# Startup scheduling of a fused layernorm, attention and FFN kernel: DMA order on the sync queue and key-row fills on GpSimd

A Trainium2 kernel in raw Bass, reviewed for correctness before it was run.

## The reference

~~~python
import numpy as np
import jax
import jax.numpy as jnp
def _softmax(x, axis=-1):
    return jax.nn.softmax(x, axis=axis)
def _gelu(x):
    return jax.nn.gelu(x, approximate=True)
def _silu(x):
    return jax.nn.silu(x)
def _sigmoid(x):
    return jax.nn.sigmoid(x)
def _layernorm(x, axis=-1, eps=1e-05):
    m = jnp.mean(x, axis=axis, keepdims=True)
    v = jnp.var(x, axis=axis, keepdims=True)
    return (x - m) / jnp.sqrt(v + eps)
def _scatter_add(tgt, idx, src, axis=0):
    return tgt.at[idx].add(src)
def _segment_sum(src, seg, n):
    return jax.ops.segment_sum(src, seg, n)
kernel_name = 'mk_prb_d1_jaxref_r8_45b23d'
def setup_inputs(seed: int=0):
    np.random.seed(seed)
    _w = jnp.asarray
    def _L0_attn_setup():
        import jax, jax.numpy as jnp
        import numpy as np
        B, T, C, H = (2, 256, 256, 16)
        D = C // H
        def _rope(x):
            t = x.shape[-2]
            d = x.shape[-1]
            freqs = jnp.arange(0, d, 2, dtype=jnp.float32) / d
            angles = jnp.arange(t, dtype=jnp.float32)[:, None] * freqs[None, :]
            emb = jnp.concatenate([jnp.sin(angles), jnp.cos(angles)], axis=-1)
            return x * emb
        key = jax.random.key(seed)
        k0, k1, k2, k3, k4 = jax.random.split(key, 5)
        s = 1.0 / np.sqrt(C)
        x = jax.random.normal(k0, (B, T, C), dtype=jnp.float32)
        qkv_w = jax.random.normal(k1, (3 * C, C), dtype=jnp.float32) * s
        qkv_b = jax.random.normal(k2, (3 * C,), dtype=jnp.float32) * s
        out_w = jax.random.normal(k3, (C, C), dtype=jnp.float32) * s
        out_b = jax.random.normal(k4, (C,), dtype=jnp.float32) * s
        return {'x': x, 'qkv_w': qkv_w, 'qkv_b': qkv_b, 'out_w': out_w, 'out_b': out_b}
    _L0_attn_in = _L0_attn_setup()
    def _L0_ffn_setup():
        import jax, jax.numpy as jnp
        import numpy as np
        BLOCK_SIZE = 32
        HIDDEN_SIZE = 256
        MLP_DIM = 2048
        NVFP4_LUT = jnp.array([0.0, 0.5, 1.0, 1.5, 2.0, 3.0, 4.0, 6.0, 0.0, -0.5, -1.0, -1.5, -2.0, -3.0, -4.0, -6.0], dtype=jnp.float32)
        def dequant_nvfp4(W_packed, scales, block=BLOCK_SIZE):
            N = W_packed.shape[0]
            low = W_packed & 15
            high = W_packed >> 4 & 15
            idx = jnp.stack([low, high], axis=-1).reshape(N, -1)
            vals = NVFP4_LUT[idx]
            K = vals.shape[1]
            vals = vals.reshape(N, K // block, block) * scales[:, :, None]
            return vals.reshape(N, K)
        key = jax.random.key(seed)
        ks = jax.random.split(key, 7)
        x = jax.random.normal(ks[0], (4, 32, HIDDEN_SIZE), dtype=jnp.float32)
        gate_W_packed = jax.random.randint(ks[1], (MLP_DIM, HIDDEN_SIZE // 2), 0, 32, dtype=jnp.int32)
        gate_scales = jax.random.uniform(ks[2], (MLP_DIM, HIDDEN_SIZE // BLOCK_SIZE), dtype=jnp.float32) * 0.1 + 0.001
        up_W_packed = jax.random.randint(ks[3], (MLP_DIM, HIDDEN_SIZE // 2), 0, 32, dtype=jnp.int32)
        up_scales = jax.random.uniform(ks[4], (MLP_DIM, HIDDEN_SIZE // BLOCK_SIZE), dtype=jnp.float32) * 0.1 + 0.001
        down_W_packed = jax.random.randint(ks[5], (HIDDEN_SIZE, MLP_DIM // 2), 0, 32, dtype=jnp.int32)
        down_scales = jax.random.uniform(ks[6], (HIDDEN_SIZE, MLP_DIM // BLOCK_SIZE), dtype=jnp.float32) * 0.1 + 0.001
        return {'x': x, 'gate_W_packed': gate_W_packed, 'gate_scales': gate_scales, 'up_W_packed': up_W_packed, 'up_scales': up_scales, 'down_W_packed': down_W_packed, 'down_scales': down_scales}
    _L0_ffn_in = _L0_ffn_setup()
    _d = {'L0_attn_x': _L0_attn_in['x'], 'L0_attn_qkv_w': _L0_attn_in['qkv_w'], 'L0_attn_qkv_b': _L0_attn_in['qkv_b'], 'L0_attn_out_w': _L0_attn_in['out_w'], 'L0_attn_out_b': _L0_attn_in['out_b'], 'L0_ffn_gate_W_packed': _L0_ffn_in['gate_W_packed'], 'L0_ffn_gate_scales': _L0_ffn_in['gate_scales'], 'L0_ffn_up_W_packed': _L0_ffn_in['up_W_packed'], 'L0_ffn_up_scales': _L0_ffn_in['up_scales'], 'L0_ffn_down_W_packed': _L0_ffn_in['down_W_packed'], 'L0_ffn_down_scales': _L0_ffn_in['down_scales']}
    _x0 = _d['L0_attn_x']
    _d['L0_attn_x'] = jax.random.normal(jax.random.fold_in(jax.random.key(seed), 1), (16, 256, 256), dtype=_x0.dtype)
    del _x0
    return _d
def reference(L0_attn_x, L0_attn_qkv_w, L0_attn_qkv_b, L0_attn_out_w, L0_attn_out_b, L0_ffn_gate_W_packed, L0_ffn_gate_scales, L0_ffn_up_W_packed, L0_ffn_up_scales, L0_ffn_down_W_packed, L0_ffn_down_scales):
    def _L0_attn_ref(x, qkv_w, qkv_b, out_w, out_b):
        import jax, jax.numpy as jnp
        import numpy as np
        B, T, C, H = (2, 256, 256, 16)
        D = C // H
        def _rope(x):
            t = x.shape[-2]
            d = x.shape[-1]
            freqs = jnp.arange(0, d, 2, dtype=jnp.float32) / d
            angles = jnp.arange(t, dtype=jnp.float32)[:, None] * freqs[None, :]
            emb = jnp.concatenate([jnp.sin(angles), jnp.cos(angles)], axis=-1)
            return x * emb
        b, t, c = x.shape
        qkv = x @ qkv_w.T + qkv_b
        qkv = qkv.reshape(b, t, 3, H, D)
        q = jnp.transpose(qkv[:, :, 0], (0, 2, 1, 3))
        k = jnp.transpose(qkv[:, :, 1], (0, 2, 1, 3))
        v = jnp.transpose(qkv[:, :, 2], (0, 2, 1, 3))
        q = _rope(q)
        k = _rope(k)
        scores = jnp.einsum('bhqd,bhkd->bhqk', q, k) / np.sqrt(D)
        causal = jnp.tril(jnp.ones((t, t), dtype=bool))
        scores = jnp.where(causal, scores, -jnp.inf)
        attn = jax.nn.softmax(scores, axis=-1)
        out = jnp.einsum('bhqk,bhkd->bqhd', attn, v).reshape(b, t, c)
        return out @ out_w.T + out_b
    def _L0_ffn_ref(x, gate_W_packed, gate_scales, up_W_packed, up_scales, down_W_packed, down_scales):
        import jax, jax.numpy as jnp
        import numpy as np
        BLOCK_SIZE = 32
        HIDDEN_SIZE = 256
        MLP_DIM = 2048
        NVFP4_LUT = jnp.array([0.0, 0.5, 1.0, 1.5, 2.0, 3.0, 4.0, 6.0, 0.0, -0.5, -1.0, -1.5, -2.0, -3.0, -4.0, -6.0], dtype=jnp.float32)
        def dequant_nvfp4(W_packed, scales, block=BLOCK_SIZE):
            N = W_packed.shape[0]
            low = W_packed & 15
            high = W_packed >> 4 & 15
            idx = jnp.stack([low, high], axis=-1).reshape(N, -1)
            vals = NVFP4_LUT[idx]
            K = vals.shape[1]
            vals = vals.reshape(N, K // block, block) * scales[:, :, None]
            return vals.reshape(N, K)
        B, S, H = x.shape
        xt = x.reshape(B * S, H)
        Wg = dequant_nvfp4(gate_W_packed, gate_scales)
        Wu = dequant_nvfp4(up_W_packed, up_scales)
        Wd = dequant_nvfp4(down_W_packed, down_scales)
        gate = jnp.einsum('th,nh->tn', xt, Wg)
        up = jnp.einsum('th,nh->tn', xt, Wu)
        gelu = jnp.tanh(0.7978845608028654 * (gate + 0.044715 * gate ** 3)) * gate * 0.5 + gate * 0.5
        inter = gelu * up
        out = jnp.einsum('tn,hn->th', inter, Wd)
        return out.reshape(B, S, H)
    x = L0_attn_x
    xn = _layernorm(x, axis=-1)
    x = x + _L0_attn_ref(xn, L0_attn_qkv_w, L0_attn_qkv_b, L0_attn_out_w, L0_attn_out_b) + _L0_ffn_ref(xn, L0_ffn_gate_W_packed, L0_ffn_gate_scales, L0_ffn_up_W_packed, L0_ffn_up_scales, L0_ffn_down_W_packed, L0_ffn_down_scales)
    return x
_drawn_inputs = setup_inputs
def setup_inputs(seed=0):
    import zlib
    import numpy as np
    out = dict(_drawn_inputs(seed))
    spreads = {}
    factors = {'L0_attn_qkv_w': 4.573, 'L0_attn_qkv_b': 8.0, 'L0_attn_out_w': 4.071, 'L0_attn_out_b': 8.0}
    for name, (base, spread) in spreads.items():
        noise = np.random.default_rng([zlib.crc32(name.encode()), seed]).standard_normal(out[name].shape)
        drawn = base * np.exp(spread * noise) if base else spread * noise
        out[name] = jnp.asarray(drawn.astype(out[name].dtype))
    for name, factor in factors.items():
        out[name] = (out[name] * factor).astype(out[name].dtype)
    return out
~~~

## The kernel before

This version passed the check below.

Parts that the change does not touch are left out, as marked.

~~~python
from contextlib import ExitStack
import numpy as np
import concourse.bass as bass
from concourse import mybir
F32 = mybir.dt.float32
F16 = mybir.dt.float16
BF16 = mybir.dt.bfloat16
I32 = mybir.dt.int32
ALU = mybir.AluOpType
ACT = mybir.ActivationFunctionType
P = 128
B, T, C, H = 16, 256, 256, 16
D = C // H
NTOK = B * T
HID = 2048
BLOCK = 32
EPS = 1e-5
WS = 16.0
CODE = 2.0 ** 14
NEG = -1e30
TWO_ONES = float(np.ones(2, np.float16).view(np.float32)[0])
HP = 20
VW = (H - 1) * HP + 32
HEADS = 4
GROUPS = H // HEADS
FILLS = 3
SLICES = 16
NW = 3 * HID
SW = NW // SLICES
CH = 512
SUB = CH // P
NTILES = HID // P
def build(nc, x, qkv_wT, qkv_b, v_b, out_wT, out_b, codes, scales, emb, mask_q, mask_k, id_f32, id_f16, id_bf16, out):
    ctx = ExitStack()
    with ctx:
        def sb(name, shape, dt):
            return ctx.enter_context(nc.sbuf_tensor(name, shape, dt))
        def sem(name):
            return ctx.enter_context(nc.semaphore(name))
        xT = sb("xT", [P, 2, 2, NTOK], F16)
        attT = sb("attT", [P, 2, 2, NTOK], F16)
        W = sb("W", [P, 2, 2, NW], F16)
        wqkv = sb("wqkv", [P, 2, 2, 3 * C], F16)
        wo = sb("wo", [P, 2, 2, C], F16)
        qs = sb("qs", [P, 2, H, T], F16)
        ks = sb("ks", [P, 2, H, T], F16)
        pT = sb("pT", [P, 2, FILLS, 512], F32)
        V = sb("V", [P, 2, 2, VW], F32)
        qk = sb("qk", [P, 4, T], F32)
        qk16 = sb("qk16", [P, 4, 2, T], F16)
        xs = sb("xs", [P, 2, C], F32)
        xn = sb("xn", [P, 2, C], F32)
        x16 = sb("x16", [P, 2, 2, C], F16)
        oT = sb("oT", [P, 2, 512], F32)
        att = sb("att", [P, 2, C], F32)
        att16 = sb("att16", [P, 2, 2, C], F16)
        emb_sb = sb("emb_sb", [P, T], F32)
        mask_q_sb = sb("mask_q_sb", [P, T], F32)
        mask_k_sb = sb("mask_k_sb", [P, 512], BF16)
        idf = sb("idf", [P, P], F32)
        idh = sb("idh", [P, P], F16)
        idb = sb("idb", [P, P], BF16)
        vb = sb("vb", [P, C], F32)
        qb = sb("qb", [P, 4], F32)
        qb16 = sb("qb16", [P, 4], F32)
        stats = sb("stats", [P, 2, 6], F32)
        moments = sb("moments", [P, 2, 2], F32)
        vareps = sb("vareps", [P, 2], F32)
        rstd = sb("rstd", [P, 2], F32)
        half = sb("half", [P, 2], F32)
        mx = sb("mx", [P, 2, H], F32)
        sh16 = sb("sh16", [P, 2, 2, H], F16)
        shT = sb("shT", [2 * H, T], F16)
        rden = sb("rden", [P, 2, H], F32)
        code = sb("code", [P, SW], I32)
        scale = sb("scale", [P, SW], F32)
        all_scales = sb("all_scales", [P, P // 16 * NW // P], F32)
        sign = sb("sign", [P, 2, SW], I32)
        wbits = sb("wbits", [P, 2, SW], I32)
        wstage = pT[:, :, :, :].rearrange("p a b c -> p (a b c)")
        wqkv_in = wstage[:, 0:6 * C].rearrange("p (a n) -> p a n", a=2)
        wo_in = wstage[:, 6 * C:8 * C].rearrange("p (a n) -> p a n", a=2)
        qs_f = qs[:, :, :, :].rearrange("p a h t -> p (a h t)")
        ks_f = ks[:, :, :, :].rearrange("p a h t -> p (a h t)").bitcast(F32)
        gel = qs_f[:, 0:2048].bitcast(F32).rearrange("p (b n) -> p b n", b=2)
        inter = qs_f[:, 2048:4096].bitcast(F32).rearrange("p (b n) -> p b n", b=2)
        inter16 = ks_f[:, 0:1024].bitcast(F16).rearrange("p (b s n) -> p b s n", b=2, s=2)
        ob = ks_f[:, 1024:1024 + C]
        xres = ks_f[:, 2048:4096].rearrange("p (b s c) -> p b s c", b=2, s=SUB)
        res = qs_f[:, 4096:8192].bitcast(F32).rearrange("p (b s c) -> p b s c", b=2, s=SUB)
        bank = [ctx.enter_context(nc.psum_tensor(f"bank{n}", [P, 512], F32)) for n in range(8)]
        bX, bO, bP, bPV = bank[0], bank[1], bank[2], bank[3]
        bA, bB = bank[4:6], bank[6:8]
        bX16 = bX[:, :].bitcast(F16)
        bO16 = bO[:, :].bitcast(F16)
        bG, bU, bOut = [bA[0], bB[0]], [bA[1], bB[1]], [bX, bP]
        ws_scales = nc.dram_tensor("ws_scales", [P // 16, NW], F32).ap()
        stack = nc.dram_tensor("stack", [2, 2, 2, D, H, T], F16).ap()
        const_in, id_in, wts_in, x_in, codes_in = sem("const_in"), sem("id_in"), sem("wts_in"), sem("x_in"), sem("codes_in")
        stack_out = sem("stack_out")
        scales_in, scales_ready, scales_out = sem("scales_in"), sem("scales_ready"), sem("scales_out")
        stack_in = [[sem(f"stack_in{v}{hf}") for hf in range(2)] for v in range(2)]
        shift_in, ob_in = sem("shift_in"), sem("ob_in")
        xres_in = [sem("xres_in0"), sem("xres_in1")]
        out_done = [sem("out_done0"), sem("out_done1")]
        qs_filled, ks_filled, half_ready, v_zero, v_ones, w_high, w_low = (
            sem("qs_filled"), sem("ks_filled"), sem("half_ready"), sem("v_zero"), sem("v_ones"), sem("w_high"), sem("w_low"))
        stats_done, moments_ready, eps_added, rstd_ready = (
            sem("stats_done"), sem("moments_ready"), sem("eps_added"), sem("rstd_ready"))
        xn_ready, x_high, x_low, xT_ready, xT_kept = (
            sem("xn_ready"), sem("x_high"), sem("x_low"), sem("xT_ready"), sem("xT_kept"))
        proj_ready, rope_done, qk_high, qk_low = sem("proj_ready"), sem("rope_done"), sem("qk_high"), sem("qk_low")
        v_ready, v_kept = sem("v_ready"), sem("v_kept")
        scores_ready, max_taken, shift_split = sem("scores_ready"), sem("max_taken"), sem("shift_split")
        shT_ready, shT_kept, rows_zeroed = sem("shT_ready"), sem("shT_kept"), sem("rows_zeroed")
        shifted_ready, exp_done, pv_done, oT_kept = (
            sem("shifted_ready"), sem("exp_done"), sem("pv_done"), sem("oT_kept"))
        o_ready, rden_ready, o_taken, att_high, att_low = (
            sem("o_ready"), sem("rden_ready"), sem("o_taken"), sem("att_high"), sem("att_low"))
        attT_ready, attT_kept = sem("attT_ready"), sem("attT_kept")
        bits_step, bits_ready, wf_ready, wf_high, wf_low = (
            sem("bits_step"), sem("bits_ready"), sem("wf_ready"), sem("wf_high"), sem("wf_low"))
        gate_ready, up_ready, gelu_done, inter_ready, inter_high, inter_low = (
            sem("gate_ready"), sem("up_ready"), sem("gelu_done"), sem("inter_ready"), sem("inter_high"), sem("inter_low"))
        down_done, acc_taken, xres_ready = (
            sem("down_done"), sem("acc_taken"), sem("xres_ready"))
        block = ctx.enter_context(nc.Block())
        FIRST, LOOP, LAST = -4, (3, 11), B + 1
        def pipeline(eng, step):
            def fixed(i):
                step(i, i % 2, lambda lag: 0 <= i + lag < B)
            for i in range(FIRST, LOOP[0]):
                fixed(i)
            with eng.Fori(0, (LOOP[1] - LOOP[0]) // 2) as j:
                for u in (0, 1):
                    step(j * 2 + (LOOP[0] + u), (LOOP[0] + u) % 2, lambda lag: True)
            for i in range(LOOP[1], LAST):
                fixed(i)
        def wait_apart(eng, semaphore, value):
            if not isinstance(value, int):
                value = eng.to_reg(value)
                eng.wait_ge(semaphore, 1)
            eng.wait_ge(semaphore, value)
        def early(i, lag, n):
            return isinstance(i, int) and i + lag < n
        @block.sync
        def _(sp):
            def load_x(b):
                sp.dma_start(xs[:, :, :], x[bass.ds(b * 2, 2)].rearrange("a p c -> p a c")).then_inc(x_in, 16)
            load_x(0)
            sp.dma_start(idh[:, :], id_f16).then_inc(id_in, 16)
            for dst, src in ((qb, qkv_b), (emb_sb, emb), (mask_q_sb, mask_q), (mask_k_sb, mask_k),
                             (idf, id_f32), (idb, id_bf16)):
                sp.dma_start(dst[:, :], src).then_inc(const_in, 16)
            sp.dma_start(vb[:, :], v_b.partition_broadcast(P)).then_inc(const_in, 16)
            def load_stack(b, v, hf):
                if not early(b, 0, 2):
                    sp.wait_ge(shifted_ready, (b - 2) * (GROUPS * FILLS) + 6 * (hf + 1))
                hs = slice(8 * hf, 8 * hf + 8)
                q0 = stack[v, 0, :, :, hs, :]
                k0 = stack[v, 1, :, :, hs, :]
                n = 8 * T
                src = bass.AP(q0.tensor, q0.offset, [[0, 2], [H * T, 2 * D], [1, n]])
                sp.dma_start(qs[0:4 * D, v, hs, :].rearrange("p h t -> p (h t)"), src).then_inc(stack_in[v][hf], 16)
                for part in range(2):
                    src = bass.AP(k0.tensor, k0.offset + part * D * H * T, [[0, 2], [H * T, D], [1, n]])
                    dst = ks[2 * part * D:2 * (part + 1) * D, v, hs, :].rearrange("p h t -> p (h t)")
                    sp.dma_start(dst, src).then_inc(stack_in[v][hf], 16)
            def step(i, u, live):
                if isinstance(i, int) and i == -1:
                    sp.wait_ge(scales_ready, 1)
                    sp.dma_start(ws_scales.rearrange("a (b n) -> (a b) n", b=16), all_scales[:, :])\
                      .then_inc(scales_out, 16)
                if live(-1):
                    sp.wait_ge(shT_kept, i)
                    for part in range(2):
                        r = 4 * D + part
                        sp.dma_start(qs[r:r + 1, 1 - u, :, :], shT[part * H:(part + 1) * H, :]).then_inc(shift_in, 16)
                if live(0) and not early(i, 0, 1):
                    load_stack(i, u, 1)
                if live(4) and not early(i, 0, 1):
                    sp.wait_ge(xn_ready, i + 4)
                    load_x(i + 4)
                if live(0):
                    if not early(i, 0, 1):
                        sp.wait_ge(bits_step, i)
                        sp.wait_ge(wf_ready, i)
                    sp.dma_start(code[:, :], codes[:, bass.ds(i * SW, SW)]).then_inc(codes_in, 16)
                    if early(i, 0, 1):
                        sp.wait_ge(scales_out, 16)
                    s0 = ws_scales[:, bass.ds(i * SW, SW)]
                    src = bass.AP(s0.tensor, s0.offset, [[NW, P // 16], [0, 16], [1, SW]])
                    sp.dma_start(scale[:, :], src).then_inc(codes_in, 16)
                if live(1):
                    sp.wait_ge(stack_out, (i + 2) * 128)
                    load_stack(i + 1, 1 - u, 0)
                    if early(i, 1, 1):
                        load_stack(0, 0, 1)
                if early(i, 0, 0):
                    sp.wait_ge(xn_ready, i + 5)
                    load_x(i + 5)
                if live(2):
                    b = i + 2
                    sp.wait_ge(qk_high, b + 1)
                    if not early(i, 2, 2):
                        for hf in range(2):
                            sp.wait_ge(stack_in[u][hf], i * 24 + (48 - 24 * u))
                    for part in range(2):
                        if part == 1:
                            sp.wait_ge(qk_low, b + 1)
                        for f in range(4):
                            h0 = 8 * (f % 2)
                            dst = stack[u, f // 2, part].rearrange("d h t -> h d t")[h0:h0 + 8]
                            sp.dma_start(dst, qk16[:, f, part, :]).then_inc(stack_out, 16)
            pipeline(sp, step)
            sp.wait_ge(pv_done, B * GROUPS)
            sp.dma_start(ob, out_b.partition_broadcast(P)).then_inc(ob_in, 16)
            xc = x.rearrange("(k s) p c -> k p s c", s=SUB)
            oc = out.rearrange("(k s) p c -> k p s c", s=SUB)
            for k in range(2):
                sp.dma_start(xres[:, k], xc[k]).then_inc(xres_in[k], 16)
            def store(k, u):
                sp.wait_ge(acc_taken, (k + 1) * 2)
                sp.dma_start(oc[k] if isinstance(k, int) else oc[bass.ds(k, 1)].rearrange("k p s c -> p (k s) c"),
                             res[:, u]).then_inc(out_done[u], 16)
            with sp.Fori(0, NTOK // CH // 2 - 1) as j:
                for u in range(2):
                    store(j * 2 + u, u)
                    sp.dma_start(xres[:, u], xc[bass.ds(j * 2 + (2 + u), 1)].rearrange("k p s c -> p (k s) c"))\
                      .then_inc(xres_in[u], 16)
            for u in range(2):
                store(NTOK // CH - 2 + u, u)
            for u in range(2):
                sp.wait_ge(out_done[u], NTOK // CH // 2 * 16)
        @block.gpsimd
        def _(pool):
            nc.gpsimd.memset(half[:, :], -0.5).then_inc(half_ready, 1)
            pool.wait_ge(half_ready, 1)
            nc.gpsimd.memset(V[:, :, :, :], 0.0).then_inc(v_zero, 1)
            pool.wait_ge(v_zero, 1)
            def fill_keys(v, n):
                nc.gpsimd.memset(ks[64:128, v, :, :].bitcast(F32), 0.0).then_inc(ks_filled, 1)
                pool.wait_ge(ks_filled, n - 1)
                nc.gpsimd.memset(ks[64:66, v, :, :].bitcast(F32), TWO_ONES).then_inc(ks_filled, 1)
                pool.wait_ge(ks_filled, n)
            def zero_rows(i, u, hf, before):
                pool.wait_ge(*before)
                wait_apart(pool, shifted_ready, (i - 1) * (GROUPS * FILLS) + 6 * (hf + 1))
                nc.gpsimd.memset(qs[64:66, 1 - u, 8 * hf:8 * hf + 8, :].bitcast(F32), 0.0).then_inc(rows_zeroed, 1)
                pool.wait_ge(rows_zeroed, (i - 1) * 2 + hf + 1)
            def x_rstd(i):
                b = i + 4
                wait_apart(pool, moments_ready, b + 1)
                nc.gpsimd.tensor_scalar(vareps[:, :], moments[:, :, 1], EPS, None, ALU.add).then_inc(eps_added, 1)
                pool.wait_ge(eps_added, b + 1)
                if not early(i, 4, 1):
                    pool.wait_ge(xn_ready, b)
                nc.gpsimd.tensor_tensor(rstd[:, :], vareps[:, :], half[:, :], ALU.pow).then_inc(rstd_ready, 1)
            def x_lo(i):
                pool.wait_ge(x_high, i + 5)
                nc.gpsimd.tensor_tensor(x16[:, :, 1, :], xn[:, :, :], x16[:, :, 0, :], ALU.subtract).then_inc(x_low, 1)
            def att_lo(i, qt):
                pool.wait_ge(att_high, (i - 2) * 2 + qt + 1)
                nc.gpsimd.tensor_tensor(att16[:, qt, 1, :], att[:, qt, :], att16[:, qt, 0, :], ALU.subtract)\
                    .then_inc(att_low, 1)
            def step(i, u, live):
                if live(-1):
                    pool.wait_ge(bits_step, i)
                    nc.gpsimd.tensor_tensor(wbits[:, :, :], wbits[:, :, :], sign[:, :, :], ALU.add)\
                        .then_inc(bits_ready, 1)
                    pool.wait_ge(codes_in, i * 32)
                    pool.wait_ge(bits_ready, i)
                    val = wbits[:, :, :].bitcast(F16).rearrange("p a (n e) -> p a n e", e=2)[:, :, :, 0]
                    sc = scale[:, :].unsqueeze(1).broadcast_to([P, 2, SW])
                    nc.gpsimd.tensor_tensor(wbits[:, :, :].bitcast(F32), val, sc, ALU.mult).then_inc(wf_ready, 1)
                if live(2):
                    b = i + 2
                    pool.wait_ge(qk_high, b + 1)
                    if not early(i, 2, 1):
                        pool.wait_ge(stack_out, b * 128)
                    nc.gpsimd.tensor_tensor(qk16[:, :, 1, :], qk[:, :, :], qk16[:, :, 0, :], ALU.subtract)\
                        .then_inc(qk_low, 1)
                if live(4) and not live(0):
                    x_rstd(i)
                    x_lo(i)
                    if early(i, 4, 2):
                        pool.wait_ge(x_low, i + 5)
                        fill_keys(i + 4, 2 * (i + 5))
                if live(1) and not early(i, 1, 2):
                    zero_rows(i, u, 0, (qk_low, i + 3) if live(2) else (wf_ready, i))
                if live(-2):
                    att_lo(i, 0)
                if live(0) and live(4):
                    x_rstd(i)
                if live(-2):
                    att_lo(i, 1)
                if live(-1):
                    pool.wait_ge(wf_high, i)
                    o = bass.ds((i - 1) * SW, SW)
                    nc.gpsimd.tensor_tensor(W[:, :, 1, o], wbits[:, :, :].bitcast(F32), W[:, :, 0, o], ALU.subtract)\
                        .then_inc(wf_low, 1)
                if live(0) and live(4):
                    x_lo(i)
                if live(1) and not early(i, 1, 2):
                    zero_rows(i, u, 1, (x_low, i + 5) if live(4) else (wf_low, i))
            pipeline(pool, step)
            for qt in range(2):
                att_lo(B + 1, qt)
            pool.wait_ge(ob_in, 16)
            def residual(k, u):
                pool.wait_ge(xres_in[u], (k // 2 + 1) * 16 if isinstance(k, int) else (k + 1) * 16)
                nc.gpsimd.tensor_tensor(xres[:, u], xres[:, u], ob.unsqueeze(1).broadcast_to([P, SUB, C]), ALU.add)\
                    .then_inc(xres_ready, 1)
            with pool.Fori(0, NTOK // CH // 2) as j:
                for u in range(2):
                    residual(j + 0, u)
        @block.scalar
        def _(act):
            act.dma_start(wqkv_in, qkv_wT).then_inc(wts_in, 16)
            act.dma_start(wo_in, out_wT).then_inc(wts_in, 16)
            act.dma_start(all_scales[:, :], scales.rearrange("a (b n) -> (a b) n", b=16)).then_inc(scales_in, 16)
            def exps(i, first, last):
                b = i - 1
                for m in range(first, last):
                    g, f = m // FILLS, m % FILLS
                    if f == 0:
                        if g < 2 and early(i, -1, 1):
                            act.wait_ge(w_low, 3)
                        else:
                            act.wait_ge(pv_done, b * GROUPS + g - 1)
                    act.wait_ge(shifted_ready, b * (GROUPS * FILLS) + m + 1)
                    nc.scalar.activation(pT[:, g % 2, f, :], bB[m % 2][:, :], ACT.Exp, scale=D ** -0.5)\
                        .then_inc(exp_done, 1)
            def keep_o(b, hf):
                act.wait_ge(pv_done, b * GROUPS + 2 * hf + 2)
                if not early(b, 0, 1):
                    act.wait_ge(o_ready, b * 2)
                nc.scalar.activation(oT[:, hf, :], bPV[:, :], ACT.Copy).then_inc(oT_kept, 1)
            def x_hi(i):
                b = i + 4
                act.wait_ge(xn_ready, b + 1)
                if not early(i, 4, 1):
                    act.wait_ge(xT_ready, b)
                nc.scalar.activation(x16[:, :, 0, :], xn[:, :, :], ACT.Copy).then_inc(x_high, 1)
            def att_hi(i, qt):
                b = i - 2
                act.wait_ge(o_taken, b * 2 + qt + 1)
                if not early(i, -2, 1):
                    act.wait_ge(attT_ready, b)
                nc.scalar.activation(att16[:, qt, 0, :], att[:, qt, :], ACT.Copy).then_inc(att_high, 1)
            def keep_attT(i):
                act.wait_ge(attT_ready, i - 1)
                nc.scalar.activation(attT[:, :, :, bass.ds((i - 2) * T, T)].rearrange("p a s t -> p (a s) t"),
                                     bO16.rearrange("p (a t) -> p a t", a=4), ACT.Copy).then_inc(attT_kept, 1)
            def step(i, u, live):
                if isinstance(i, int) and i == FIRST + 1:
                    act.wait_ge(wts_in, 32)
                    nc.scalar.activation(wqkv[:, :, 0, :], wqkv_in, ACT.Copy, scale=WS).then_inc(w_high, 1)
                    nc.scalar.activation(wo[:, :, 0, :], wo_in, ACT.Copy, scale=WS).then_inc(w_high, 1)
                if live(-2):
                    keep_o(i - 2, 1)
                if live(-1):
                    exps(i, 0, 1)
                if live(3):
                    b = i + 3
                    act.wait_ge(xT_ready, b + 1)
                    nc.scalar.activation(xT[:, :, :, bass.ds(b * T, T)].rearrange("p a s t -> p (a s) t"),
                                         bX16.rearrange("p (a t) -> p a t", a=4), ACT.Copy).then_inc(xT_kept, 1)
                if live(-1):
                    exps(i, 1, 3)
                if live(2):
                    b = i + 2
                    act.wait_ge(rope_done, (b + 1) * 2)
                    if not early(i, 2, 1):
                        act.wait_ge(stack_out, b * 128)
                    nc.scalar.activation(qk16[:, :, 0, :], qk[:, :, :], ACT.Copy).then_inc(qk_high, 1)
                if live(4) and not live(0):
                    x_hi(i)
                if live(-1):
                    exps(i, 3, 4)
                    act.wait_ge(wf_ready, i)
                    nc.scalar.activation(W[:, :, 0, bass.ds((i - 1) * SW, SW)], wbits[:, :, :].bitcast(F32), ACT.Copy)\
                        .then_inc(wf_high, 1)
                    exps(i, 4, 6)
                if live(-2):
                    att_hi(i, 0)
                if live(-1):
                    exps(i, 6, 7)
                    keep_o(i - 1, 0)
                    exps(i, 7, 9)
                if live(-2):
                    att_hi(i, 1)
                if live(-1):
                    exps(i, 9, 10)
                if live(0) and live(4):
                    x_hi(i)
                if live(-1):
                    exps(i, 10, 12)
                if live(-2):
                    keep_attT(i)
                if live(0):
                    act.wait_ge(shT_ready, i + 1)
                    if not early(i, 0, 1):
                        act.wait_ge(shift_in, i * 32)
                    nc.scalar.activation(shT[:, :], bX16[0:2 * H, 0:T], ACT.Copy).then_inc(shT_kept, 1)
            pipeline(act, step)
            def mlp(n, v):
                act.wait_ge(gate_ready, n + 1)
                if not (isinstance(n, int) and n < 2):
                    act.wait_ge(inter_ready, n - 1)
                nc.scalar.activation(gel[:, v], bG[v][:, :], ACT.Gelu_apprx_tanh, scale=1.0 / WS).then_inc(gelu_done, 1)
                act.wait_ge(inter_ready, n + 1)
                if not (isinstance(n, int) and n < 2):
                    act.wait_ge(down_done, n - 1)
                nc.scalar.activation(inter16[:, v, 0, :], inter[:, v, :], ACT.Copy).then_inc(inter_high, 1)
            keep_o(B - 1, 1)
            mlp(0, 0)
            att_hi(B + 1, 0)
            mlp(1, 1)
            att_hi(B + 1, 1)
            mlp(2, 0)
            mlp(3, 1)
            keep_attT(B + 1)
            with act.Fori(0, NTOK // CH * NTILES // 2 - 2) as j:
                for v in range(2):
                    mlp(j * 2 + (4 + v), v)
        @block.vector
        def _(dve):
            nc.vector.memset(qs[64:128, 0, :, :].bitcast(F32), 0.0).then_inc(qs_filled, 1)
            def prepare():
                nc.vector.memset(qs[64:128, 1, :, :].bitcast(F32), 0.0).then_inc(qs_filled, 1)
                dve.wait_ge(w_high, 1)
                nc.vector.scalar_tensor_tensor(out=wqkv[:, :, 1, :], in0=wqkv_in, scalar=WS, in1=wqkv[:, :, 0, :],
                                               op0=ALU.mult, op1=ALU.subtract).then_inc(w_low, 1)
                dve.wait_ge(const_in, 7 * 16)
                nc.vector.tensor_scalar(qb16[:, :], qb[:, :], WS, None, ALU.mult).then_inc(w_low, 1)
                dve.wait_ge(scales_in, 16)
                nc.vector.tensor_scalar(all_scales[:, :], all_scales[:, :], CODE * WS, None, ALU.mult)\
                    .then_inc(scales_ready, 1)
                dve.wait_ge(w_high, 2)
                nc.vector.scalar_tensor_tensor(out=wo[:, :, 1, :], in0=wo_in, scalar=WS, in1=wo[:, :, 0, :],
                                               op0=ALU.mult, op1=ALU.subtract).then_inc(w_low, 1)
                dve.wait_ge(w_low, 2)
                dve.wait_ge(v_zero, 1)
                for a in range(2):
                    for kt in range(2):
                        nc.vector.memset(V[:, a, kt, D:D + (H - 1) * HP + 1:HP], 1.0).then_inc(v_ones, 1)
            def rope(i, pair):
                b = i + 2
                dve.wait_ge(proj_ready, b * 2 + pair + 1)
                if pair == 0 and not early(i, 2, 1):
                    dve.wait_ge(qk_low, b)
                for n in range(2):
                    f = 2 * pair + n
                    last = nc.vector.scalar_tensor_tensor(
                        out=qk[:, f, :], in0=bP[:, n * T:(n + 1) * T], scalar=qb16[:, f:f + 1], in1=emb_sb[:, :],
                        op0=ALU.add, op1=ALU.mult)
                last.then_inc(rope_done, 1)
            def x_stats(i):
                b = i + 4
                dve.wait_ge(x_in, (b + 1) * 16)
                for tt in range(2):
                    last = nc.vector.bn_stats(stats[:, tt, :], xs[:, tt, :])
                last.then_inc(stats_done, 1)
            def x_moments(i):
                wait_apart(dve, stats_done, i + 5)
                for tt in range(2):
                    last = nc.vector.bn_aggr(moments[:, tt, :], stats[:, tt, :])
                last.then_inc(moments_ready, 1)
            def x_scale(i):
                b = i + 4
                dve.wait_ge(rstd_ready, b + 1)
                if not early(i, 4, 1):
                    dve.wait_ge(x_low, b)
                for tt in range(2):
                    last = nc.vector.tensor_scalar(xn[:, tt, :], xs[:, tt, :], moments[:, tt, 0:1],
                                                   rstd[:, tt:tt + 1], ALU.subtract, ALU.mult)
                last.then_inc(xn_ready, 1)
            def row_max(i, first, last_fill):
                for m in range(first, last_fill):
                    g, f = m // FILLS, m % FILLS
                    wait_apart(dve, scores_ready, i * (GROUPS * FILLS) + m + 1)
                    s = bA[m % 2]
                    for n in range(HEADS if f == 0 else 2):
                        if f == 0:
                            h, qt, w = HEADS * g + n, 0, P
                        else:
                            h, qt, w = HEADS * g + 2 * (f - 1) + n, 1, T
# ... lines 489 to 503 left out
            def step(i, u, live):
                if isinstance(i, int) and i == FIRST + 1:
                    prepare()
                if live(0):
# ... lines 508 to 563 left out
            def hidden(n, v):
                dve.wait_ge(gelu_done, n + 1)
                dve.wait_ge(up_ready, n + 1)
                if not (isinstance(n, int) and n < 2):
                    dve.wait_ge(inter_low, n - 1)
                nc.vector.scalar_tensor_tensor(out=inter[:, v, :], in0=bU[v][:, :], scalar=1.0 / WS, in1=gel[:, v],
# ... lines 570 to 603 left out
        def _(pe):
# ... lines 605 to 611 left out
            def transpose_x(i):
                b = i + 3
                pe.wait_ge(x_high, b + 1)
                pe.wait_ge(x_low, b + 1)
                if not early(i, -1, 0):
                    pe.wait_ge(shT_kept, i)
# ... lines 618 to 625 left out
            def project_qk(i, pair):
                b = i + 2
                if pair == 0:
# ... lines 629 to 632 left out
                    if not early(i, -1, 0):
                        pe.wait_ge(v_kept, i)
                    elif not early(i, 2, 1):
                        pe.wait_ge(rope_done, b * 2)
                else:
# ... lines 638 to 653 left out
            def transpose_shift(i):
                pe.wait_ge(shift_split, i * 2 + 2)
                pe.wait_ge(xT_kept, min(i + 4, B) if isinstance(i, int) else i + 4)
                for qt in range(2):
                    last = nc.tensor.transpose(bX16[0:2 * H, qt * P:(qt + 1) * P],
                                               sh16[:, qt, :, :].rearrange("p s h -> p (s h)"), idh[:, :])
                last.then_inc(shT_ready, 1)
            def free_bank(taken, n0, k):
                if not (isinstance(n0, int) and n0 + k < 2):
                    pe.wait_ge(taken, n0 + (k - 1))
            def scores(i, u, m):
                g, f = m // FILLS, m % FILLS
                if m % 6 == 0:
                    hf = m // 6
                    pe.wait_ge(stack_in[u][hf], i * 24 + (48 - 24 * u))
                    if not early(i, 0, 2):
                        pe.wait_ge(rows_zeroed, (i - 2) * 2 + hf + 1)
                    elif m == 0:
                        pe.wait_ge(qs_filled, 2)
                        pe.wait_ge(ks_filled, 4)
# ... lines 674 to 747 left out
            def gate_up(k, n):
                t0 = k * NTILES + n
                tok = bass.ds(k * CH, CH)
                v = n % 2
                if not (isinstance(k, int) and t0 < 2):
                    pe.wait_ge(gelu_done, t0 - 1)
                three(bG[v][:, :], lambda a, s: W[:, a, s, tile_cols(0, n)], lambda a, s: xT[:, a, s, tok], True, True)\
                    .then_inc(gate_ready, 1)
                if not (isinstance(k, int) and t0 < 2):
                    pe.wait_ge(inter_ready, t0 - 1)
                three(bU[v][:, :], lambda a, s: W[:, a, s, tile_cols(1, n)], lambda a, s: xT[:, a, s, tok], True, True)\
                    .then_inc(up_ready, 1)
            def project_out(k, halves):
                if isinstance(k, int) and k == 0:
                    pe.wait_ge(attT_kept, CH // T)
                    pe.wait_ge(v_kept, B)
# ... lines 764 to 785 left out
            def step(i, u, live):
                do = {"A": (0, scores), "S": (-1, shifted), "V": (-1, lambda i, u, g: values(i - 1, 1 - u, g))}
                def run(order):
                    for item in order.split():
                        lag, unit = do[item[0]]
                        if live(lag):
                            unit(i, u, int(item[1:]))
                run("A0")
                if live(-2):
                    values(i - 2, u, GROUPS - 1)
                last_step = isinstance(i, int) and i == B
                if last_step:
                    pe.wait_ge(wf_low, -(-2 * HID // SW))
# ... lines 799 to 863 left out
def kernel(L0_attn_x, L0_attn_qkv_w, L0_attn_qkv_b, L0_attn_out_w, L0_attn_out_b, L0_ffn_gate_W_packed,
# ... lines 865 to 880 left out
    arrays = {
# ... lines 882 to 891 left out
        "emb": np.tile(emb.T / np.float32(WS), (P // D, 1)),
        "mask_q": np.concatenate([np.zeros((P, P), np.float32), tri], axis=1),
        "mask_k": np.tile(tri.T, (1, 4)).astype(ml_dtypes.bfloat16),
# ... lines 895 to 900 left out
    aps = [nc.dram_tensor(n, v.shape, mybir.dt.from_np(v.dtype), kind="ExternalInput").ap() for n, v in arrays.items()]
    out = nc.dram_tensor("out", (NTOK // P, P, C), F32, kind="ExternalOutput").ap()
# ... lines 903 to 906 left out
~~~

## The change

The change re-times work in the pipeline's fill steps, the ones before batch 0 reaches the score stage. On the sync queue, the first stack loads now go ahead of the write of the scaled FP4 block scales to DRAM, and the stores of rotated q/k go ahead of the prefetch of the next x batch. On GpSimd, the constant key rows of the second `ks` buffer are filled one step later, so that the first batches' q/k low halves are produced sooner. Steady-state steps and all arithmetic stay the same.

~~~diff
--- before.py
+++ after.py
@@ -166,12 +166,8 @@
                     src = bass.AP(k0.tensor, k0.offset + part * D * H * T, [[0, 2], [H * T, D], [1, n]])
                     dst = ks[2 * part * D:2 * (part + 1) * D, v, hs, :].rearrange("p h t -> p (h t)")
                     sp.dma_start(dst, src).then_inc(stack_in[v][hf], 16)
             def step(i, u, live):
-                if isinstance(i, int) and i == -1:
-                    sp.wait_ge(scales_ready, 1)
-                    sp.dma_start(ws_scales.rearrange("a (b n) -> (a b) n", b=16), all_scales[:, :])\
-                      .then_inc(scales_out, 16)
                 if live(-1):
                     sp.wait_ge(shT_kept, i)
                     for part in range(2):
                         r = 4 * D + part
@@ -195,11 +191,11 @@
                     sp.wait_ge(stack_out, (i + 2) * 128)
                     load_stack(i + 1, 1 - u, 0)
                     if early(i, 1, 1):
                         load_stack(0, 0, 1)
-                if early(i, 0, 0):
-                    sp.wait_ge(xn_ready, i + 5)
-                    load_x(i + 5)
+                        sp.wait_ge(scales_ready, 1)
+                        sp.dma_start(ws_scales.rearrange("a (b n) -> (a b) n", b=16), all_scales[:, :])\
+                          .then_inc(scales_out, 16)
                 if live(2):
                     b = i + 2
                     sp.wait_ge(qk_high, b + 1)
                     if not early(i, 2, 2):
@@ -211,8 +207,11 @@
                         for f in range(4):
                             h0 = 8 * (f % 2)
                             dst = stack[u, f // 2, part].rearrange("d h t -> h d t")[h0:h0 + 8]
                             sp.dma_start(dst, qk16[:, f, part, :]).then_inc(stack_out, 16)
+                if early(i, 0, 0):
+                    sp.wait_ge(xn_ready, i + 5)
+                    load_x(i + 5)
             pipeline(sp, step)
             sp.wait_ge(pv_done, B * GROUPS)
             sp.dma_start(ob, out_b.partition_broadcast(P)).then_inc(ob_in, 16)
             xc = x.rearrange("(k s) p c -> k p s c", s=SUB)
@@ -282,11 +281,14 @@
                         .then_inc(qk_low, 1)
                 if live(4) and not live(0):
                     x_rstd(i)
                     x_lo(i)
-                    if early(i, 4, 2):
+                    if early(i, 4, 1):
+                        pool.wait_ge(x_low, 1)
+                        fill_keys(0, 2)
+                    elif early(i, 4, 3) and not early(i, 4, 2):
                         pool.wait_ge(x_low, i + 5)
-                        fill_keys(i + 4, 2 * (i + 5))
+                        fill_keys(1, 4)
                 if live(1) and not early(i, 1, 2):
                     zero_rows(i, u, 0, (qk_low, i + 3) if live(2) else (wf_ready, i))
                 if live(-2):
                     att_lo(i, 0)
~~~

## The check

The check is the build for the chip, then a run in the instruction-level simulator with its race detector on. The run must end, and the outputs must be finite and agree with the reference within bounds. The ways it can end:

A. it passes
B. a data race: two accesses to the same memory (SBUF, PSUM or DRAM) that nothing orders, a PSUM bank conflict among them
C. a semaphore race: a wait that different increments can meet, or an increment or clear that is not ordered with a wait and can change what the wait sees
D. deadlock or hang: instructions wait on each other for ever, whether the build finds the cycle, the simulator stops, or the run times out
E. NaN or inf turns up in an output or on the way
F. wrong values: finite, but they differ from the reference by more than the check allows
G. a read of memory that was never written or still holds another tile's data, or an access out of bounds
H. the build refuses the kernel: no space, an operand or instruction that the hardware rules do not allow, or a check of the builder such as low-precision accumulation
I. the chip stops the program with an error

## The review, before the run

The pipeline runs fixed steps i = -4..2, a loop over 3..10, and fixed steps 11..16. Every edited branch requires an integer i below 0, so only the prologue changes.

**Deadlock from moving `load_x(i + 5)` (highest risk).** The sync queue now waits on `qk_high` and `qk_low` before it prefetches x.
- At i = -4 and -3, `live(2)` is false, so x(1) and x(2) load as before.
- At i = -2 it waits for `qk_high` 1 and `qk_low` 1, stores, then waits for `xn_ready` 3 and loads x(3).
- `qk_high` 1 needs `rope_done` 2 from batch 0. ScalarE reaches it after copying xT for batch 1. `qk_low` 1 is the first GpSimd instruction of step -2. The x work of that step is batch 2 (`b = i + 4`), already loaded in step -3. Nothing there needs x(3).
- At i = -1 it waits for `stack_out` 128, `scales_ready` 1, `qk_high` 2 and `qk_low` 2, then loads x(4) after `xn_ready` 4. The x work of step -1 is batch 3, which was issued at the end of step -2. x(4) is first needed in step 0.

The Vector step body is partly hidden. A call such as `x_stats(i + 1)` before `rope(i)` would close a cycle. `b = i + 4` in `x_stats`, `x_scale`, `x_rstd` and `x_hi`, with PE's `transpose_x` at `b = i + 3`, points to `x_stats(i)` in step i. The steady-state load of x(i + 4) in step i agrees. This is the place that deserves the least trust.

**xs reuse.** `load_x(b)` still follows `xn_ready` b. The statistics read precedes that through `stats_done`, `moments_ready` and `rstd_ready`. Only one x load is in flight, so `x_in` counts remain unambiguous. Batches 1..4 load in the prologue and 5..15 at i = 1..11, so none is lost or repeated.

**ws_scales.** `live(1)` together with `early(i, 1, 1)` holds only at i = -1, so the DMA is issued exactly once. It still follows `scales_ready`, which Vector raises in `prepare()` at step -3. `prepare()` waits only on initial loads, `w_high`, `v_zero` and Vector's own `w_low`, so there is no cycle. The reader at i = 0 still has `sp.wait_ge(scales_out, 16)`. Nothing else visible writes `all_scales` after the scaling.

**Lost transitive ordering.** `load_stack(0, ...)` no longer follows the `scales_ready` wait. It writes partitions 0..63 of `qs` and `ks`; the Vector and GpSimd memsets write 64..127. Its DRAM source is covered by `stack_out` 128. The first two loads have no earlier reader to protect.

**ks fills.** i = -4 takes the first branch: `x_low` 1, then `fill_keys(0, 2)`. i = -3 fails `not early(i, 4, 2)`. i = -2 passes (2 < 3 and not 2 < 2), waits `x_low` 3 and runs `fill_keys(1, 4)`. i = -1 fails `early(i, 4, 3)`. `ks_filled` goes 1, 2, 3, 4, and the inner waits at n-1 and n fit. PE waits `ks_filled` 4 at m = 0 of batch 0, before any score reads these rows, and GpSimd step -2 does not depend on scores. Both buffers are filled once, so no uninitialised rows appear.

**GpSimd ordering without the fill in step -3.** Step -3 now passes straight to step -2, the shape the old version already had from -2 to -1. `vareps` and `rstd` are protected by the `moments_ready`, `eps_added` and `xn_ready` waits, not by the fill.

**qk16 and stack.** Stores still follow `qk_high` and `qk_low`. Both overwriting engines still wait `stack_out` b*128, at eight DMAs of 16 per batch. The `stack_in` counts of 48 per fill are untouched.

**PSUM, shapes and numerics.** No bank, operand, dtype or instruction form changes. The moved DMAs keep identical access patterns, so build legality and precision match the version that passed.

Chances: A 92%, B 2%, C 1%, D 3%, E 0.5%, F 0.5%, G 0.5%, H 0.3%, I 0.2%.
Forecast: A.

## The result

The version passed the check.

## Which parts matter

Each of these was run through the same check:

- the change without its part at lines 170 to 173 (from `if isinstance(i, int) and i == -1:`) of the kernel before: failed with a data race ("RaceCondition: Single-core race (core 0) / WRITE(ws_scales) without proper synchronization with prior op WRITE(ws_scales) that updates scales_out to 16, but this WRITE only waited on scales_out >= 0. Both are SDMA packets (numbered per (queue, engine) ring, over the whole run, in the order their producers registered them): prior is packets on HWDGE queue of SP (qSPDynamicHW) engines 0,1,2,3,4,5,6,7,8,9,10,11,12,13,14,15 (#20 on engine 0); current is packets on HWDGE queue of SP (qSPDynamicHW) engines 0,1,2,3,4,5,6,7,8,9,10,11,12,13,14,15 (#27 on engine 0")
- the change without its part at lines 199 to 201 (from `if early(i, 0, 0):`) of the kernel before: failed with a data race ("RaceCondition: Single-core race (core 0) / WRITE(xs) without proper synchronization with prior op WRITE(xs) that updates x_in to 32, but this WRITE only waited on x_in >= 16. Both are SDMA packets (numbered per (queue, engine) ring, over the whole run, in the order their producers registered them): prior is packets on HWDGE queue of SP (qSPDynamicHW) engines 0,1,2,3,4,5,6,7,8,9,10,11,12,13,14,15 (#9 on engine 0); current is packets on HWDGE queue of SP (qSPDynamicHW) engines 0,1,2,3,4,5,6,7,8,9,10,11,12,13,14,15 (#10 on engine 0): same ring (engine 0), b")
- the change without its part at lines 215 to 215 (from `pipeline(sp, step)`) of the kernel before: deadlocked ("DeadlockException: Deadlock detected! / simulate(): machine quiescent with 34 timeline(s) still parked — deadlock: /   core 0 I-1656: parked on SemWait { wait: SyncWait { sync_type: semaphore, id: 103, ant_name: Some("x_in"), wait_mode: sem_ge_imm, wait_value: Some(32), wait_reg: None }, receive_overhead_ns: 7 }")

## Why

The change moves work inside steps -4 to -1, and each moved DMA must still be issued exactly once, in a place where its waits can be met. Three runs with a part left out test that directly.

**Scaled block scales, `ws_scales`.** The old store at the top of step -1 is removed. One store stands under `if early(i, 1, 1):`, which together with `live(1)` is true only at i = -1.
- With the old store kept as well, the run failed with a write-write race on `ws_scales`. Both stores have `scales_ready` 1 as their own wait, and no wait on `scales_out` stands between them, so nothing orders the second write after the first. The tool says it "only waited on scales_out >= 0".
- The packet numbers agree with a count of one engine-0 packet per DMA, from #0. Nine initial loads give #0 to #8, and x(1) and x(2) give #9 and #10. At i = -2, eight stores give #11 to #18 and x(3) gives #19. The first store is then #20, the six DMAs of two `load_stack` calls are #21 to #26, and the second store is #27.
- The reader is still covered by `sp.wait_ge(scales_out, 16)` before the first `scale` load. Dropping both stores would leave that wait with no increment; no run shows this outcome. The run without lines 199 to 201 seems to lack both stores, since the diff puts the new store in that same part, but it stopped earlier at its race on `xs`.

**The x prefetch, `load_x(i + 5)`.** `early(i, 0, 0)` holds for i = -4 to -1, so batches 1 to 4 are loaded there. The load at `live(4) and not early(i, 0, 1)` takes batches 5 to 15 at i = 1 to 11. `xs` is one buffer, and `sp.wait_ge(xn_ready, i + 5)` shows only that the previous batch has been consumed.
- With the old call kept, step -4 issues `load_x(1)` twice on the same `xn_ready` 1. The second write has only the first batch behind it (`x_in >= 16`), while the first copy raises `x_in` to 32. The run reported this race on packets #9 and #10, as the count above gives.
- With the old call gone and the new one missing, the run deadlocked on `x_in` 32. `x_stats` waits for `(b + 1) * 16`, so 32 is batch 1. No DMA for batch 1 is then in the sync queue. The next `load_x` in code order is `load_x(5)` at i = 1, behind `qk_high` waits at i = -2 and -1 and its own `xn_ready` 5.

**The new position behind the q/k stores.** On the sync queue, x(3) now follows the waits on `qk_high` 1 and `qk_low` 1 at i = -2. The x(4) load follows `qk_high` 2 and `qk_low` 2 at i = -1. Batch 0's q/k needs no x beyond batch 2, and x(2) is issued at i = -3. Batch 1's q/k needs no x beyond batch 3, and x(3) is issued at the end of i = -2. So the added waits close no cycle. Part of Vector's step body is not printed; the passing run closes that gap.

**Key rows.** At i = -4 the first branch runs `fill_keys(0, 2)`. The `elif` selects i + 4 = 2, hence i = -2, and runs `fill_keys(1, 4)`. `ks_filled` still climbs 1, 2, 3, 4, and PE waits for 4 before its first scores. The fills write partitions 64 to 127 and the stack loads write 0 to 63. Choosing a step that never comes would leave PE's wait at 4 unmet; not run.

No run isolates the key-fill part; only the whole change's pass supports it. No run shows whether the new order is faster.

## On a chip

The pass shows ordering and values in the simulator, not time: whether the earlier stack stores shorten the startup needs a profile on hardware, and nothing shown measures it. The Trainium skill's DMA page says that DMAs on one queue are not ordered and that only a full completion count shows data has landed; the code's waits on `x_in`, `scales_out` and `stack_out` are for full counts, so the reordering does not rest on queue order.

## The review in hindsight

The forecast was right. Two counts decided it: "so the DMA is issued exactly once" for `ws_scales`, and "Batches 1..4 load in the prologue and 5..15 at i = 1..11, so none is lost or repeated" for x. The three runs with a part left out break exactly these counts, twice by a repeated DMA that raced and once by a missing load that deadlocked.

The deadlock trace for the moved prefetch was also the right place to spend effort. It found that batch 0's `qk_high` and `qk_low` need nothing later than x(2), and it openly left Vector's unprinted step order as the least trusted point. The passing run settles that point. The reading of the key-fill branches step by step is sound, though no run isolates it.

## What to carry to other kernels

When a DMA is moved within one queue, count its issues over every fixed step and loop trip. A second copy into a single buffer races with the first if both wait on the same earlier event, and a lost copy can park the consumer on a count that never comes. A shared queue gives no ordering between two such DMAs, so look for the wait on the first one's full completion. Then list the waits that now stand in front of the moved DMA and check that none of them needs the data it brings.
